# A change to a kernel

A Trainium2 kernel in raw Bass for eight cores. Each change is traced through the code before it is run; then its result is given, and at the end why.

## The inputs

From the reference program:

~~~python
kernel_name = 'mk_flamingo_gated_d1_seqx_r4_ea8c8d'
~~~

The reference program's inputs, by name, type and shape, before any split over the cores:

~~~text
x: float32 [8, 256, 1024]
ctx_4096: float32 [8, 256, 1024]
g_xattn: float32 [1]
g_ffn: float32 [1]
L0_ffn_rmsnorm_weight: float32 [1024]
L0_ffn_Wg: float32 [2752, 1024]
L0_ffn_Wu: float32 [2752, 1024]
L0_ffn_Wd: float32 [1024, 2752]
~~~

## The kernel

This version passes the check below. Parts that the changes do not touch are left out, as marked.

~~~python
import math
from contextlib import ExitStack
import concourse.bass as bass
from concourse import mybir
from concourse.alu_op_type import AluOpType as ALU
F32 = mybir.dt.float32
BF16 = mybir.dt.bfloat16
F16 = mybir.dt.float16
ACT = mybir.ActivationFunctionType
AX_X = mybir.AxisListType.X
AX_XY = mybir.AxisListType.XY
CORES = 8
P = 128
B, L, D, I = 8, 2 * P, 1024, 2752
HALF = D // 2
HEADS = HALF // P
NT = L // P
NK = D // P
NI = -(-I // P)
LAST = I - (NI - 1) * P
TOPK = int(2 * math.log(L))
MAGIC = 1.5 * 2.0 ** 23
HALF_MAGIC = 1536.0
LOW_MAGIC = MAGIC + 0x6600
QMAX = 127.0
TAKEN = -3.0e38
LN_EPS = 1e-5
RMS_EPS = 1e-6
assert 8 < TOPK < 16 and LAST == P // 2 and B == CORES
UNITS = NI + NK
WD_SLOTS = 3
SLOT_OF = [0, 1, 2, 3, 0, 1, 2, 3, 0, 1, 2, 3, 4, 5, 6, 7, 0, 1, 2, 3, 4, 5]
GU_SLOTS = 8
WD_RING = WD_SLOTS + 3
WD_OVER = 8
WD_SPLIT = 14 * P
LAST_SPLIT = 7 * P
WT_SLOTS = 14
WDT_SLOTS = 6
WORK_BANKS = 4
T_SLOTS = 4
C_FWD = 0
C_FWDS = 2 * P
C_FWDU = 4 * P
C_INV = 6 * P
C_AGG = C_INV + 4 * P
C_SUM = C_AGG + 4 * P
C_IDENT = C_SUM + P
C_END = C_IDENT + P
def dft_constants():
    import numpy as np
    t = np.arange(L, dtype=np.float64)[:, None]
    out = np.zeros((P, C_END), np.float64)
    for eo in range(2):
        f = (2 * np.arange(64) + eo)[None, :]
        re, im = np.cos(2 * np.pi * f * t / L), -np.sin(2 * np.pi * f * t / L)
        m = np.concatenate([re, im], axis=1)
# ... lines 58 to 60 left out
        u = m[:P].copy()
        u[P - 1] += m[P:].sum(axis=0)
        out[:, C_FWDU + eo * P:C_FWDU + (eo + 1) * P] = u
        out[:, C_FWDS + eo * P:C_FWDS + (eo + 1) * P] = np.roll(m[:P], 64, axis=1)
        lag = np.arange(L)[None, :]
        c = 2 * np.cos(2 * np.pi * f.T * lag / L) / L
        s = 2 * np.sin(2 * np.pi * f.T * lag / L) / L
# ... lines 68 to 78 left out
            out[:, C_INV + j * P:C_INV + (j + 1) * P] = m[:, :P]
            out[:, C_AGG + j * P:C_AGG + (j + 1) * P] = a[:, :P]
    out[0, C_SUM:C_SUM + P] = 1.0
    out[:, C_IDENT:C_END] = np.eye(P)
    return out.astype(np.float32)
def rows(i):
    return P if i < NI - 1 else LAST
def tiles_of(u):
    if u < NI - 1:
        return [(0, NK), (NK, 2 * NK)]
    if u == NI - 1:
        return [(0, NK)]
    return [(a, min(a + NK, NI)) for a in range(0, NI, NK)]
Q_AFTER = 12
RMS_LOAD = 9
DOWN_LOAD = 21
TRANSPOSED = []
for _u in range(UNITS):
    if _u == Q_AFTER:
        TRANSPOSED += [("q", t) for t in range(NT)]
    TRANSPOSED += [(_u, n) for n in range(len(tiles_of(_u)))]
PAIRS = NK // 2
WEIGHTS_AT = (1, 4)
ABREAST = 2
POOL_ADDS = 2
ROWS_AT = 2
def _two(*names):
    return [name + (i,) for name in names for i in range(2)]
WORK = (_two(("k", 0), ("ks", 0), ("q", 0)) + [("corr", 0, 1), ("corr", 0, 0)]
        + _two(("k", 1), ("u", 0), ("q", 1), ("u", 1), ("wt", 0)) + [("wf", 0, i) for i in range(4)]
        + [("corr", 1, 1), ("corr", 1, 0)] + [("agg", 0, 0)] + _two(("wt", 1),)
        + [("wf", 1, i) for i in range(4)] + [("agg", 0, 1), ("agg", 1, 0), ("agg", 1, 1)]
        + [("s",), None]
        + [("gu", i) for i in range(NI)]
        + [("rows", 0), ("mx",), ("rb",)] + [("down", c) for c in range(ROWS_AT)]
        + [("rows", 1)] + [("down", c) for c in range(ROWS_AT, PAIRS)] + [("last",)])
def work_use(*name):
    at = WORK.index(name)
    return at % WORK_BANKS, sum(WORK[n] is not None for n in range(at % WORK_BANKS, at, WORK_BANKS))
def transposed_before(u, n):
    return TRANSPOSED.index((u, n))
SCALED = [18, 20, 21, 22, 23, 24, 25, 26, 27, 28, 28]
TRANSPOSED_BY = [14, 16, 18, 20, 21, 22, 23, 23, 23, 23, 24]
ROUNDED = [(0, 0, 4), (0, 4, 8), (0, 8, 14), (0, 14, NI), (1, 0, 12), (1, 12, NI)]
def split(u):
    return WD_SPLIT if u < UNITS - 1 else LAST_SPLIT
def rounded_before(u):
    return 2 * u if u < NI else 2 * NI - 1 + u - NI
def program(nc, io, out):
    ctx = ExitStack()
    with ctx:
        def sb(name, shape, dt=F32):
            return ctx.enter_context(nc.sbuf_tensor(name, shape, dt))
        def sem(name):
            return ctx.enter_context(nc.semaphore(name))
        const = sb("const", [P, C_END])
        xl = sb("xl", [P, NT, D])
        raw = sb("raw", [P, WD_SLOTS * I])
        wT = sb("wT", [P, WT_SLOTS, 2, NK, P], BF16)
        ones = sb("ones", [P, P])
# ... lines 139 to 152 left out
        Z = sb("Z", [P, HEADS])
# ... lines 154 to 157 left out
        mv = cols[:, 48:52].rearrange("p (t k) -> p t k", t=NT)
        mv2 = cols[:, 52:56].rearrange("p (t k) -> p t k", t=NT)
        REGION = 24 * D
        region = sb("region", [P, REGION])
        taken = [0]
        def part(n):
            taken[0] += n
            assert taken[0] <= REGION
            return region[:, taken[0] - n:taken[0]]
        def quarters(ap):
            return ap.rearrange("p (k e c) -> p k e c", k=2, e=2)
        def halves(ap):
            return ap.rearrange("p (e c) -> p e c", e=2)
        def heads(ap):
            return ap.rearrange("p (n l) -> p n l", n=HEADS)
        ck = part(2 * D).rearrange("p (t d) -> p t d", t=NT)
        KS = [quarters(part(2 * D)) for _ in range(2)]
        US = [quarters(part(2 * D)) for _ in range(2)]
        PT, S1_0 = (quarters(part(2 * D)) for _ in range(2))
        folds = part(2 * D)
        qf, kf = halves(folds[:, 0:D]), halves(folds[:, D:2 * D])
        q_1 = qf
        S1, WS = [S1_0, PT], [halves(part(D)), halves(folds[:, 0:D])]
        qn = halves(part(D))
        CR = heads(part(D))
        R_room = part(D)
        R = heads(R_room)
        w_rms = ck[:, 0, :]
        W = heads(part(D))
        WT = halves(part(D))
        ODD = heads(part(HALF))
        taken[0] = 0
        GROUPS = [(0, 8), (8, 16), (16, 18), (18, 20)]
        hid = part((NI + len(GROUPS)) * L).rearrange("p (n l e) -> p n l e", l=L, e=2)
        q2_pairs = part(NI * L // 2).bitcast(BF16).rearrange("p (n l e) -> p n l e", l=L, e=2)
        wdT = part(WDT_SLOTS * NI * P // 2).bitcast(BF16).rearrange("p (s n d) -> p s n d", s=WDT_SLOTS, n=NI)
        more_raw = region[:, 4 * 2 * D:8 * 2 * D]
        U_room = part(max(NT * D, I))
        U = U_room[:, 0:NT * D].rearrange("p (t d) -> p t d", t=NT)
        qT = part(NK * L // 2).bitcast(BF16).rearrange("p (k l) -> p k l", k=NK)
        gs = [part(2 * L).rearrange("p (i l) -> p i l", i=2) for _ in range(2)]
        mx, sbc = part(L), part(L)
        dg = part(L).rearrange("p (t k) -> p t k", t=NT)
        dg2 = part(L).rearrange("p (t k) -> p t k", t=NT)
        def hidden_unit(i):
            return hid[:, i // 2, :, i % 2]
        wsd_rows = const[:, 0:NK * P].rearrange("p (j d) -> p j d", j=NK)
        dgw = const[:, NK * P:2 * NK * P].rearrange("p (j d) -> p j d", j=NK)
        o = gs
        work = ctx.enter_context(nc.psum_tensor("work", [P, WORK_BANKS, 512], F32))
        slots = ctx.enter_context(nc.psum_tensor("slots", [P, T_SLOTS, NK, P], F16))
        fwd_in = sem("fwd_in")
        fwds_in = sem("fwds_in")
        const_in = sem("const_in")
        agg_in = sem("agg_in")
        gate_in = sem("gate_in")
        rms_in = sem("rms_in")
        k_swapped = sem("k_swapped")
        u_swapped = [sem(f"u_swapped{h}") for h in range(2)]
        x_in = [[sem(f"x_in{t}_{c}") for c in range(2)] for t in range(NT)]
        ctx_in = [sem(f"ctx_in{h}") for h in range(2)]
        fold_done = [sem(f"fold_done{h}") for h in range(2)]
        gu_in = [sem(f"gu_in{n}") for n in range(GU_SLOTS)]
        wd_in = [sem(f"wd_in{n}") for n in range(WD_RING)]
        wsu_in = sem("wsu_in")
        result_out = sem("result_out")
        bank_full = [sem(f"bank_full{n}") for n in range(WORK_BANKS)]
        bank_free = [sem(f"bank_free{n}") for n in range(WORK_BANKS)]
        slot_full, slot_free = sem("slot_full"), sem("slot_free")
        set_up = sem("set_up")
        gate_done = sem("gate_done")
        row_max_done = sem("row_max_done")
        row_scale_done = sem("row_scale_done")
        row_inverse_done = sem("row_inverse_done")
        max_inverse_done = sem("max_inverse_done")
        rounded_by_pool = sem("rounded_by_pool")
        rest_rounded = sem("rest_rounded")
        stats_done = sem("stats_done")
        mean_done = sem("mean_done")
# ... lines 237 to 241 left out
        products_done = sem("products_done")
# ... lines 243 to 283 left out
        hidden_inverse_done = sem("hidden_inverse_done")
        out_scale_done = sem("out_scale_done")
        hidden_diag_done = sem("hidden_diag_done")
        hidden_scaled = sem("hidden_scaled")
        hidden_rounded = sem("hidden_rounded")
        row_diag_done = sem("row_diag_done")
        down_scaled = sem("down_scaled")
        out_done = sem("out_done")
        last_hidden_done = sem("last_hidden_done")
        ident = const[:, C_IDENT:C_END]
        def table(first, j):
            return const[:, first + j * P:first + (j + 1) * P]
        def low(ap):
            return ap.bitcast(F16).rearrange("p (n two) -> p n two", two=2)[:, :, 0]
        def raw_gu(u):
            at, n = (SLOT_OF[u] if SLOT_OF[u] < 4 else (SLOT_OF[u] + 2) % 4) * 2 * D, 2 if u < NI - 1 else 1
            room = raw if SLOT_OF[u] < 4 else more_raw
            return room[:, at:at + n * D].rearrange("p (g d) -> p g d", g=n)
        wT_room = wT[:, WD_OVER:WT_SLOTS].rearrange("p s g k d -> p (s g k d)").bitcast(F32)
        def raw_wd(j):
            room = j % WD_RING
            if room == 0:
                return U_room[:, 0:I]
            if room > WD_SLOTS:
                at = (room - WD_SLOTS - 1) * I
                return wT_room[:, at:at + I]
            at = (room - 1) * I
            return raw[:, at:at + I]
        def raw_range(u):
            if u < NI:
                at = SLOT_OF[u] * 2 * D
                return at, at + (2 * D if u < NI - 1 else D)
            at = ((u - NI) % WD_RING - 1) * I
            return at, at + I
        def raw_before(u):
            a0, a1 = raw_range(u)
            if u == NI:
                return TRANSPOSED.index(("q", NT - 1)) + 1
            if u < NI:
                over = [v for v in range(u) if SLOT_OF[v] == SLOT_OF[u]]
            else:
                room = (u - NI) % WD_RING
                over = [v for v in range(u) if v >= NI and (v - NI) % WD_RING == room or v < NI and SLOT_OF[v] < 4
                        and 1 <= room <= WD_SLOTS and raw_range(v)[0] < a1 and a0 < raw_range(v)[1]]
            return transposed_before(over[-1], len(tiles_of(over[-1])) - 1) + 1 if over else 0
        def loads_before(u):
            return sum(1 for v in range(u) if SLOT_OF[v] == SLOT_OF[u])
        def full(eng, *name):
            b, n = work_use(*name)
            eng.wait_ge(bank_full[b], n + 1)
            return work[:, b, :]
        def freed(*name):
            return bank_free[work_use(*name)[0]]
        def wait_emptied(eng, *name):
            b, n = work_use(*name)
            eng.wait_ge(bank_free[b], n + 1)
        x_d = io["x"].rearrange("(t p) d -> p t d", p=P)
        c_d = io["ctx"].rearrange("(t p) d -> p t d", p=P)
        wd_d = io["wd"].rearrange("(j p) i -> j p i", p=P)
        out_d = out.rearrange("(t p) d -> p t d", p=P)
        block = ctx.enter_context(nc.Block())
        @block.sync
        def _(sp):
            def load(u):
                if raw_before(u):
                    sp.wait_ge(slot_full, raw_before(u))
                if u < NI and SLOT_OF[u] >= 4 and not loads_before(u):
                    full(sp, "agg", min(SLOT_OF[u] - 4, 1), 1)
                if u < NI - 1:
                    sp.dma_start(raw_gu(u), io["wgu"][u]).then_inc(gu_in[SLOT_OF[u]], 16)
                elif u == NI - 1:
                    sp.dma_start(raw_gu(u)[:, 0, :], io["wgu_last"]).then_inc(gu_in[SLOT_OF[u]], 16)
                else:
                    j = u - NI
                    if j % WD_RING > WD_SLOTS:
                        full(sp, "gu", WT_SLOTS - 1)
                    sp.dma_start(raw_wd(j), wd_d[j]).then_inc(wd_in[j % WD_RING], 16)
            def swap_held(h):
                for i in range(2):
                    wait_emptied(sp, "u", h, i)
                last = ck[P - 1:P, 1, h * HALF:(h + 1) * HALF]
                for dst, src in ((US[h][64:P, 1], US[h][0:64, 0]), (US[h][1:64, 1], US[h][65:P, 0]),
                                 (US[h][0:1, 1, 1], US[h][64:65, 0, 1]),
                                 (US[h][0:1, 1, 0], last)):
                    sp.dma_start(dst, src).then_inc(u_swapped[h], 16)
            for h in range(2):
                c = slice(h * HALF, (h + 1) * HALF)
                sp.dma_start(ck[:, :, c], c_d[:, :, c]).then_inc(ctx_in[h], 16)
                if h == 0:
                    sp.dma_start(const[:, 0:C_FWDS], io["const"][:, 0:C_FWDS]).then_inc(fwd_in, 16)
                    for t in range(NT):
                        for half in range(2):
                            d = slice(half * HALF, (half + 1) * HALF)
                            sp.dma_start(xl[:, t, d], x_d[:, t, d]).then_inc(x_in[t][half], 16)
                    sp.dma_start(const[:, C_FWDS:C_FWDU], io["const"][:, C_FWDS:C_FWDU]).then_inc(fwds_in, 16)
                    load(0)
                    load(1)
                    for first, end in ((C_IDENT, C_END), (C_FWDU, C_AGG)):
                        sp.dma_start(const[:, first:end], io["const"][:, first:end]).then_inc(const_in, 16)
            for n, name in enumerate(("g_x", "g_f")):
                sp.dma_start(gates[:, n:n + 1], io[name].partition_broadcast(P)).then_inc(gate_in, 16)
            for u in range(2, RMS_LOAD):
                if u == 4:
                    sp.dma_start(const[:, C_AGG:C_IDENT], io["const"][:, C_AGG:C_IDENT]).then_inc(agg_in, 16)
                load(u)
                if u == 4:
                    swap_held(0)
            swap_held(1)
            sp.wait_ge(u_swapped[1], 64)
            sp.dma_start(w_rms, io["w_rms"].partition_broadcast(P)).then_inc(rms_in, 16)
            for u in [*range(RMS_LOAD, DOWN_LOAD), NI, *range(DOWN_LOAD, NI), *range(NI + 1, UNITS)]:
                load(u)
                if u == NI + 3:
                    sp.wait_ge(row_scale_done, NI)
                    sp.dma_start(wsu_last[0:LAST, :], ws[LAST:P, NI - 1, 0:1]).then_inc(wsu_in, 16)
            tiles = [(j, 0, NT) for j in range(PAIRS - 1)] + [(PAIRS - 1, t, t + 1) for t in range(NT)]
            for n, (j, t0, t1) in enumerate(tiles):
                sp.wait_ge(out_done, n + 1)
                c = slice(j * 2 * P, (j + 1) * 2 * P)
                sp.dma_start(out_d[:, t0:t1, c], xl[:, t0:t1, c]).then_inc(result_out, 16)
            sp.wait_ge(result_out, 16 * len(tiles))
        @block.gpsimd
        def _(pool):
            done = [0]
            def weights(end):
                for u in range(done[0], end):
                    n = 2 if u < NI - 1 else 1
                    pool.wait_ge(max_inverse_done, u + 1)
                    pool.tensor_scalar(rw[:, u, 0:n], ram[:, u, 0:n], QMAX, 1.0e8, ALU.mult, ALU.min).then_inc(row_inverse_done, 1)
                    pool.tensor_scalar(ws[:, u, 0:n], am[:, u, 0:n], 1.0 / QMAX, 1e-8, ALU.mult, ALU.max).then_inc(row_scale_done, 1)
                    pool.wait_ge(row_inverse_done, u + 1)
                    if u < NI:
                        for g in range(2 if u < NI - 1 else 1):
                            pool.tensor_scalar(raw_gu(u)[:, g, :], raw_gu(u)[:, g, :], rw[:, u, g:g + 1], LOW_MAGIC,
                                               ALU.mult, ALU.add).then_inc(rounded_by_pool, 1)
                    else:
                        t = raw_wd(u - NI)[:, 0:split(u)]
                        pool.tensor_scalar(t, t, rw[:, u, 0:1], LOW_MAGIC, ALU.mult, ALU.add).then_inc(rounded_by_pool, 1)
                done[0] = max(end, done[0])
            def fold_second():
                c = slice(HALF, D)
                pool.wait_ge(ctx_in[1], 16)
                for dst, src, reader in ((kf, ck[:, :, c], "ks"), (qf, qn, "q")):
                    if reader == "q":
                        pool.wait_ge(queries_done, 4)
                    full(pool, reader, 0, 1)
                    pool.tensor_tensor(dst[:, 0, :], src[:, 0, :], src[:, 1, :], ALU.add).then_inc(fold_done[1], 1)
                    pool.tensor_tensor(dst[:, 1, :], src[:, 0, :], src[:, 1, :], ALU.subtract).then_inc(fold_done[1], 1)
            def products():
                full(pool, "corr", 0, 0)
                for i in range(2):
                    wait_emptied(pool, "q", 1, i)
                for n in range(2):
                    if n == 0:
                        for i in range(2):
                            wait_emptied(pool, "k", 1, i)
                    else:
                        pool.wait_ge(k_swapped, 32)
                    pool.tensor_tensor(PT[:, n], q_1, KS[1][:, n], ALU.mult).then_inc(products_done, 1)
            def key_products(h):
                for i in range(2):
                    wait_emptied(pool, "wf", h, i)
                for k in range(2):
                    pool.tensor_tensor(KS[h][:, k], KS[h][:, k], WS[h], ALU.mult).then_inc(key_prod_done, 1)
            def held_products(h):
                for k in range(2):
                    pool.wait_ge(weighted_done, 2 * h + k + 1)
                    pool.tensor_tensor(US[h][:, k], US[h][:, k], WS[h], ALU.mult).then_inc(held_prod_done, 1)
            pool.memset(minus_half[:, :], -0.5).then_inc(set_up, 1)
            pool.memset(ones[:, :], 1.0).then_inc(set_up, 1)
            pool.wait_ge(set_up, 2)
            pool.wait_ge(var_done, 1)
            pool.tensor_tensor(rstd, veps, minus_half[:, :], ALU.pow).then_inc(rstd_done, 1)
            weights(1)
            fold_second()
            weights(3)
            products()
            weights(5)
            key_products(0)
            held_products(0)
            weights(8)
            key_products(1)
            held_products(1)
            weights(12)
            pool.wait_ge(var2_done, NT)
            pool.tensor_tensor(rstd2, veps2, minus_half[:, :], ALU.pow).then_inc(rstd2_done, 1)
            pool.wait_ge(x1_done, 4)
            pool.memset(hidden_unit(NI - 1), 0.0).then_inc(last_zeroed, 1)
            pool.wait_ge(mean_sq_eps_done, 1)
            pool.tensor_tensor(r2, ms2, minus_half[:, :], ALU.pow).then_inc(rms_root_done, 1)
            for p in range(NI // 2 - 1):
                weights(SCALED[p - 1] if p else Q_AFTER + 4)
                for i in (2 * p, 2 * p + 1):
                    wait_emptied(pool, "gu", i)
                    pool.wait_ge(silu_done, i + 1)
                    pool.tensor_tensor(hidden_unit(i), hidden_unit(i), gs[p % 2][:, i % 2, :], ALU.mult).then_inc(hidden_done, 1)
            weights(SCALED[-1])
            weights(UNITS)
            for j in range(POOL_ADDS):
                pool.wait_ge(down_scaled, 2 * (j + 1))
                c = slice(j * 2 * P, (j + 1) * 2 * P)
                pool.tensor_tensor(xl[:, :, c], xl[:, :, c], o[j % 2][:, :, :], ALU.add).then_inc(out_done, 1)
        @block.scalar
        def _(act):
            done = [0]
            def empty_slot(at, out_ap, src):
                act.wait_ge(slot_full, at + 1)
                act.activation(out_ap, src, ACT.Copy, bias=-HALF_MAGIC).then_inc(slot_free, 1)
            def weights(end):
                for u in range(done[0], end):
                    if WT_SLOTS <= u < NI:
                        b, n = work_use("gu", u - WT_SLOTS)
                        act.wait_ge(bank_full[b], n + 1)
                    j = u - NI
                    if j >= WDT_SLOTS:
                        b, n = work_use("down", (j - WDT_SLOTS) // 2)
                        act.wait_ge(bank_full[b], n + 1)
                    for n, (b0, b1) in enumerate(tiles_of(u)):
                        at = transposed_before(u, n)
                        dst = wT[:, u % WT_SLOTS, n] if u < NI else wdT[:, j % WDT_SLOTS, b0:b1, :]
                        empty_slot(at, dst, slots[:, at % T_SLOTS, 0:b1 - b0, :])
                done[0] = max(end, done[0])
            rounded = [NI]
            def round_down(end):
                for u in range(rounded[0], end):
                    act.wait_ge(row_inverse_done, u + 1)
                    t = raw_wd(u - NI)[:, split(u):I]
                    act.activation(t, t, ACT.Copy, bias=LOW_MAGIC, scale=rw[:, u, 0:1]).then_inc(rest_rounded, 1)
                rounded[0] = max(end, rounded[0])
            def normalise_second():
                act.wait_ge(fold_done[0], 4)
                for t in range(NT):
                    act.activation(qn[:, t, :], xl[:, t, HALF:D], ACT.Identity,
                                   bias=nmr[:, t:t + 1], scale=rstd[:, t:t + 1]).then_inc(queries_done, 1)
            def empty(out_ap, *name):
                act.activation(out_ap, full(act, *name), ACT.Copy).then_inc(freed(*name), 1)
            def keys(h):
                for i in range(2):
                    empty(KS[h][:, 0, i, :], "k", h, i)
                if h == 0:
                    for i in range(2):
                        empty(KS[h][:, 1, i, :], "ks", h, i)
            def swap_keys():
                for i in range(2):
                    wait_emptied(act, "k", 1, i)
                for to in (0, 64):
                    act.dma_start(KS[1][to:to + 64, 1], KS[1][64 - to:P - to, 0]).then_inc(k_swapped, 16)
            def held(h):
                for i in range(2):
                    empty(US[h][:, 0, i, :], "u", h, i)
            def odd(h):
                if h == 1:
                    act.wait_ge(corr_done, 2)
                act.activation(ODD[:, :, :], heads(full(act, "corr", h, 1)), ACT.Copy).then_inc(freed("corr", h, 1), 1)
            def exponents(h):
                act.wait_ge(nmax_done, h + 1)
                if h == 1:
                    full(act, "wt", 0, 1)
                for n in range(HEADS):
                    act.activation(W[:, n, :], CR[:, n, :], ACT.Exp, bias=nmax[:, n:n + 1]).then_inc(exp_done, 1)
            def normalise_weights(h):
                act.wait_ge(inverse_sum_done, h + 1)
                for n in range(HEADS):
                    act.activation(W[:, n, :], W[:, n, :], ACT.Copy, scale=rz[:, n:n + 1]).then_inc(weights_done, 1)
            def weight_spectra(h, step):
                if step == 0:
                    if h == 1:
                        full(act, "wf", 0, 3)
                    for i in range(2):
                        empty(WT[:, i, :], "wt", h, i)
                else:
                    for i in range(2):
                        empty(WS[h][:, i, :], "wf", h, i)
# ... lines 557 to 590 left out
            for t in range(NT):
                at = transposed_before("q", t)
                empty_slot(at, qT[:, :, t * P:(t + 1) * P], slots[:, at % T_SLOTS])
            act.activation(sbc, full(act, "s")[:, 0:L], ACT.Copy).then_inc(freed("s"), 1)
            def down_scale(j):
                act.wait_ge(row_scale_done, NI + j + 1)
                act.activation(dgw[:, j, :], ident, ACT.Copy, scale=ws[:, NI + j, 0:1]).then_inc(row_diag_done, 1)
            for p in range(NI // 2):
                weights((done[0] + TRANSPOSED_BY[p]) // 2)
                for i in (2 * p, 2 * p + 1):
                    act.wait_ge(gate_scaled, p + 1 if i < NI - 1 else p + 2)
                    n = rows(i)
                    t = gs[p % 2][0:n, i % 2, :]
# ... lines 604 to 616 left out
            def down_rows(n):
                empty(wsd_rows[:, n * NK // 2:(n + 1) * NK // 2, :], "rows", n)
# ... lines 619 to 622 left out
                down_scale(j)
            weights(UNITS)
            down_rows(1)
        @block.vector
        def _(dve):
            done = [0]
            def link(ins, s_, n):
                ins.then_inc(s_, 1)
                dve.wait_ge(s_, n)
            def largest_rows(u):
                if u < NI:
                    dve.wait_ge(gu_in[SLOT_OF[u]], 16 * (loads_before(u) + 1))
                    src = raw_gu(u)
                else:
                    j = u - NI
                    dve.wait_ge(wd_in[j % WD_RING], 16 * (j // WD_RING + 1))
                    src = raw_wd(j)
                n = 2 if u < NI - 1 else 1
                dve.tensor_reduce(am[:, u, 0:n], src, AX_X, ALU.max, apply_absolute_value=True).then_inc(row_max_done, 1)
            def inverse_maxima(u):
                n = 2 if u < NI - 1 else 1
                dve.wait_ge(row_max_done, u + 1)
                dve.reciprocal(ram[:, u, 0:n], am[:, u, 0:n]).then_inc(max_inverse_done, 1)
            def weights(end):
                for u in range(done[0], end):
                    largest_rows(u)
                    inverse_maxima(u)
                done[0] = max(end, done[0])
            def fold(dst, src, n):
                dve.tensor_tensor(dst[:, n, :], src[:, 0, :], src[:, 1, :],
                                  (ALU.add, ALU.subtract)[n]).then_inc(fold_done[0], 1)
            def products():
                for i in range(2):
                    full(dve, "q", 0, i)
                b = work_use("q", 0, 0)[0]
                queries = work[:, b:b + 2, :]
                for n in range(2):
                    for i in range(2):
                        wait_emptied(dve, ("k", "ks")[n], 0, i)
                    dve.tensor_tensor(PT[:, n], queries, KS[0][:, n], ALU.mult).then_inc(products_done, 1)
                dve.wait_ge(products_done, 2)
                for i in range(2):
                    dve.sem_inc(freed("q", 0, i), 1)
            def correlations(h):
                even = heads(full(dve, "corr", h, 0))
                wait_emptied(dve, "corr", h, 1)
                if h == 1:
                    dve.wait_ge(exp_done, HEADS)
                dve.tensor_tensor(CR[:, :, 0:P], even, ODD[:, :, :], ALU.add).then_inc(corr_done, 1)
                dve.tensor_tensor(CR[:, :, P:L], even, ODD[:, :, :], ALU.subtract).then_inc(corr_done, 1)
                dve.wait_ge(corr_done, 2 * (h + 1))
                dve.sem_inc(freed("corr", h, 0), 1)
            def largest(h):
                if h == 1:
                    dve.wait_ge(mask_done, HEADS)
                for n in range(HEADS):
                    dve.max(M1[:, n, :], CR[:, n, :]).then_inc(top8_done, 1)
                for n in range(HEADS):
                    dve.wait_ge(top8_done, HEADS * h + n + 1)
                    if n == HEADS - 1:
                        dve.tensor_scalar(nmax[:, :], M1[:, :, 0], -1.0, None, ALU.mult).then_inc(nmax_done, 1)
                    dve.match_replace(R[:, n, :], M1[:, n, :], CR[:, n, :], TAKEN).then_inc(taken8_done, 1)
                for n in range(HEADS):
                    dve.wait_ge(taken8_done, HEADS * h + n + 1)
                    dve.max(M2[:, n, :], R[:, n, :]).then_inc(top16_done, 1)
                dve.wait_ge(top16_done, HEADS * (h + 1))
                link(dve.memset(M2[:, :, TOPK - 8:8], TAKEN), pad_done, h + 1)
                for n in range(HEADS):
                    dve.match_replace(R[:, n, :], M2[:, n, :], R[:, n, :], TAKEN).then_inc(taken16_done, 1)
            def keep(h):
                for n in range(HEADS):
                    dve.wait_ge(taken16_done, HEADS * h + n + 1)
                    dve.wait_ge(exp_done, HEADS * h + n + 1)
                    dve.scalar_tensor_tensor(out=W[:, n, :], in0=R[:, n, :], scalar=-1.0e38, in1=W[:, n, :],
                                             op0=ALU.is_lt, op1=ALU.mult, accum_out=Z[:, n:n + 1]).then_inc(mask_done, 1)
                dve.wait_ge(mask_done, HEADS * (h + 1))
                if h == 1:
                    dve.wait_ge(weights_done, HEADS)
                dve.reciprocal(rz[:, :], Z[:, :]).then_inc(inverse_sum_done, 1)
            def weighted(h):
                dve.wait_ge(u_swapped[h], 64)
                for i in (2, 3):
                    full(dve, "wf", h, i)
                b = work_use("wf", h, 2)[0]
                spectrum = work[:, b:b + 2, :]
                for k in range(2):
                    dve.tensor_tensor(S1[h][:, k], US[h][:, k], spectrum, ALU.mult).then_inc(weighted_done, 1)
                dve.wait_ge(weighted_done, 2 * (h + 1))
                for i in (2, 3):
                    dve.sem_inc(freed("wf", h, i), 1)
            def residual(h, t):
                c = slice(h * HALF, (h + 1) * HALF)
                dve.wait_ge(gate_done, 1)
                dve.scalar_tensor_tensor(out=xl[:, t, c], in0=full(dve, "agg", h, t), scalar=tanhs[:, 0:1],
                                         in1=xl[:, t, c], op0=ALU.mult, op1=ALU.add).then_inc(x1_done, 1)
                dve.wait_ge(x1_done, 2 * h + t + 1)
                dve.sem_inc(freed("agg", h, t), 1)
                dve.bn_stats(bn[:, 1, t, h, :], xl[:, t, c]).then_inc(stats2_done, 1)
            dve.wait_ge(ctx_in[0], 16)
            for n in range(2):
                fold(kf, ck[:, :, 0:HALF], n)
            for t in range(NT):
                for c in range(2):
# ... lines 726 to 730 left out
            dve.wait_ge(mean_done, 2)
            dve.tensor_scalar(veps, mv[:, :, 1], LN_EPS, None, ALU.add).then_inc(var_done, 1)
            dve.wait_ge(rstd_done, 1)
            dve.scalar_tensor_tensor(out=nmr, in0=mv[:, :, 0], scalar=-1.0, in1=rstd,
                                     op0=ALU.mult, op1=ALU.mult).then_inc(shift_done, 1)
            dve.wait_ge(shift_done, 1)
            for t in range(NT):
                dve.tensor_scalar(qn[:, t, :], xl[:, t, 0:HALF], rstd[:, t:t + 1], nmr[:, t:t + 1], ALU.mult,
                                  ALU.add).then_inc(queries_done, 1)
            dve.wait_ge(queries_done, 2)
            for n in range(2):
                fold(qf, qn, n)
            weights(1)
            products()
            weights(3)
            correlations(0)
            largest(0)
            keep(0)
            weights(7)
            weighted(0)
            correlations(1)
            largest(1)
            keep(1)
            residual(0, 0)
            weights(9)
            weighted(1)
            residual(0, 1)
            weights(12)
            def normalised(t):
                dve.wait_ge(stats2_done, NT + t + 1)
                dve.bn_aggr(mv2[:, t, :], bn[:, 1, t, :, :]).then_inc(mean2_done, 1)
                dve.wait_ge(mean2_done, t + 1)
                dve.tensor_scalar(veps2[:, t:t + 1], mv2[:, t, 1:2], LN_EPS, None, ALU.add).then_inc(var2_done, 1)
                dve.scalar_tensor_tensor(out=U[:, t, :], in0=xl[:, t, :], scalar=mv2[:, t, 0:1], in1=w_rms,
                                         op0=ALU.subtract, op1=ALU.mult).then_inc(centred_done, 1)
            def largest_token(t):
                dve.wait_ge(centred_done, t + 1)
                dve.tensor_reduce(amx[:, t:t + 1], U[:, t, :], AX_X, ALU.max, apply_absolute_value=True).then_inc(token_max_done, 1)
            dve.wait_ge(rms_in, 16)
            residual(1, 0)
            normalised(0)
            largest_token(0)
            residual(1, 1)
            normalised(1)
            dve.wait_ge(rstd2_done, 1)
            link(dve.tensor_tensor(rr2, rstd2, rstd2, ALU.mult), rstd2_sq_done, 1)
            link(dve.tensor_tensor(ms, rr2, mv2[:, :, 1], ALU.mult), mean_sq_done, 1)
            dve.tensor_scalar(ms2, ms, RMS_EPS, None, ALU.add).then_inc(mean_sq_eps_done, 1)
            largest_token(1)
            dve.wait_ge(rms_root_done, 1)
# ... lines 781 to 785 left out
            dve.tensor_tensor(sc, a, rs, ALU.mult).then_inc(round_scale_done, 1)
            dve.tensor_scalar(s_127, s, 1.0 / QMAX, None, ALU.mult).then_inc(scale_127_done, 1)
            weights(Q_AFTER + 4)
            def gate(p):
                for i in (2 * p, 2 * p + 1):
                    full(dve, "gu", i)
                if p == 0:
                    wait_emptied(dve, "s")
                if p >= 2:
                    dve.wait_ge(hidden_done, 2 * (p - 1))
                b = work_use("gu", 2 * p)[0]
                dve.tensor_tensor(gs[p % 2][:, :, :], work[:, b:b + 2, 0:L],
                                  sbc.unsqueeze(1).broadcast_to([P, 2, L]), ALU.mult).then_inc(gate_scaled, 1)
            def last_gate(i):
                n, p = rows(i), i // 2
                bank = full(dve, "gu", i)
                dve.wait_ge(hidden_done, 2 * (p - 1))
                dve.tensor_tensor(gs[p % 2][0:n, i % 2, :], bank[0:n, 0:L], sbc[0:n, :], ALU.mult).then_inc(gate_scaled, 1)
# ... lines 804 to 813 left out
            def largest_of_group(p):
                for g, (g0, g1) in enumerate(GROUPS):
                    if g1 == 2 * p:
                        dve.wait_ge(hidden_done, g1)
                        dve.tensor_reduce(hidden_unit(NI + g), hid[:, g0 // 2:g1 // 2].rearrange("p n l e -> p l n e"),
                                          AX_XY, ALU.max,
                                          apply_absolute_value=True).then_inc(group_done, 1)
# ... lines 821 to 849 left out
            for n, (t, g0, g1) in enumerate(ROUNDED):
# ... lines 851 to 856 left out
                if n == len(ROUNDED) - 1:
                    dve.sem_inc(freed("rb"), 1)
                dve.tensor_scalar(q2_pairs[:, g0 // 2:g1 // 2, c].rearrange("p n l e -> p n (l e)"), part_of, MAGIC, -MAGIC, ALU.add, ALU.add).then_inc(hidden_rounded, 1)
            def scale_down(j, t, bank):
                dve.scalar_tensor_tensor(out=o[j % 2][:, t, :], in0=bank[:, t * 2 * P:(t + 1) * 2 * P],
                                         scalar=s2g[:, t:t + 1], in1=wsd_rows[:, 2 * j:2 * j + 2, :].rearrange("p j d -> p (j d)"),
                                         op0=ALU.mult, op1=ALU.mult).then_inc(down_scaled, 1)
            def add(j, t0, t1):
                c = slice(j * 2 * P, (j + 1) * 2 * P)
                dve.tensor_tensor(xl[:, t0:t1, c], xl[:, t0:t1, c], o[j % 2][:, t0:t1, :], ALU.add).then_inc(out_done, 1)
# ... lines 867 to 889 left out
        def _(pe):
            done = [0]
            def use(*name):
                b, n = work_use(*name)
                if n:
                    pe.wait_ge(bank_free[b], n)
                return work[:, b, :]
            def filled(mm, *name):
                mm.then_inc(bank_full[work_use(*name)[0]], 1)
            def slot(u, n):
                at = transposed_before(u, n)
                if at >= T_SLOTS:
                    pe.wait_ge(slot_free, at - T_SLOTS + 1)
                return slots[:, at % T_SLOTS]
            def weights(end):
                for u in range(done[0], end):
                    for n, (b0, b1) in enumerate(tiles_of(u)):
                        dst = slot(u, n)
                        for blk in range(b0, b1):
                            if u < NI:
                                if blk == b0:
                                    pe.wait_ge(rounded_by_pool, rounded_before(u) + n + 1)
                                src = raw_gu(u)[:, n, (blk - b0) * P:(blk - b0 + 1) * P]
                                mm = pe.transpose(dst[:, blk - b0, :], low(src), ident16[:, :])
                            else:
                                if blk == 0:
                                    pe.wait_ge(rounded_by_pool, rounded_before(u) + 1)
                                if blk == split(u) // P:
                                    pe.wait_ge(rest_rounded, u - NI + 1)
                                r = rows(blk)
                                mm = pe.transpose(dst[0:r, blk - b0, :], low(raw_wd(u - NI)[:, blk * P:blk * P + r]),
                                                  ident16[:, :])
                        mm.then_inc(slot_full, 1)
                done[0] = max(end, done[0])
            def spectrum(name, first, src, h):
                for i in range(2):
                    filled(pe.matmul(use(name, h, i), table(first, i), src[:, i, :], start=True, stop=True), name, h, i)
            def spectra(h):
                pe.wait_ge(fold_done[h], 2)
                spectrum("k", C_FWD, kf, h)
                if h == 0:
                    pe.wait_ge(fwds_in, 16)
                    spectrum("ks", C_FWDS, kf, h)
                else:
                    held(0)
                pe.wait_ge(fold_done[h], 4)
                spectrum("q", C_FWD, qf, h)
            def held(h):
                last = ck[:, 1, h * HALF:(h + 1) * HALF].unsqueeze(1).broadcast_to([P, 2, HALF])
                spectrum("u", C_FWDU, last, h)
            def correlations(h):
                pe.wait_ge(products_done, 2 * (h + 1))
                for eo in (1, 0):
                    bank = heads(use("corr", h, eo))
                    for n in range(HEADS):
                        for kind in range(2):
                            mm = pe.matmul(bank[:, n, :], PT[:, kind, eo, n * P:(n + 1) * P], table(C_INV, 2 * kind + eo),
                                           start=(kind == 0), stop=(kind == 1))
                    filled(mm, "corr", h, eo)
            def weight_transposes(h):
                pe.wait_ge(weights_done, HEADS * (h + 1))
                for half in range(2):
                    bank = use("wt", h, half)
                    for n in range(HEADS):
                        mm = pe.transpose(bank[:, n * P:(n + 1) * P], W[:, n, half * P:(half + 1) * P], ident)
                    filled(mm, "wt", h, half)
            def weight_spectra(h):
                for i in range(4):
                    if i % 2 == 0:
                        wait_emptied(pe, "wt", h, i // 2)
                    filled(pe.matmul(use("wf", h, i), table(C_FWD, i % 2), WT[:, i // 2, :], start=True, stop=True),
                           "wf", h, i)
            def aggregate(h, t):
                bank = use("agg", h, t)
                if t == 0:
                    pe.wait_ge(weighted_done, 2 * (h + 1))
                    for j in range(4):
                        pe.matmul(bank, table(C_AGG, j), S1[h][:, j // 2, j % 2, :], start=(j == 0), stop=False)
                    pe.wait_ge(key_prod_done, 2 * (h + 1))
                    for j in range(4):
                        mm = pe.matmul(bank, table(C_AGG, j), KS[h][:, j // 2, j % 2, :], start=False, stop=(j == 3))
                else:
                    pe.wait_ge(held_prod_done, 2 * (h + 1))
                    for j in range(4):
                        pe.matmul(bank, table(C_AGG, j), US[h][:, j // 2, j % 2, :], start=(j == 0), stop=False)
                    mm = pe.matmul(bank, const[:, C_SUM:C_SUM + P], S1[h][:, 1, 0, :], start=False, stop=True)
                filled(mm, "agg", h, t)
            pe.wait_ge(fwd_in, 16)
            spectra(0)
            pe.wait_ge(const_in, 32)
            pe.wait_ge(ident_done, 1)
            weights(1)
            correlations(0)
            spectra(1)
            weights(3)
            held(1)
            weight_transposes(0)
            weight_spectra(0)
            weights(4)
            correlations(1)
            weights(5)
            pe.wait_ge(agg_in, 16)
            aggregate(0, 0)
            weights(7)
            weight_transposes(1)
            weight_spectra(1)
            aggregate(0, 1)
            weights(8)
            aggregate(1, 0)
            aggregate(1, 1)
            weights(Q_AFTER)
            pe.wait_ge(set_up, 2)
            for t in range(NT):
                dst = slot("q", t)
                pe.wait_ge(tokens_rounded, t + 1)
                for k in range(NK):
                    mm = pe.transpose(dst[:, k, :], low(U[:, t, k * P:(k + 1) * P]), ident16[:, :])
                mm.then_inc(slot_full, 1)
            pe.wait_ge(token_diag_done, 2)
            filled(pe.matmul(use("s")[:, 0:L], ones[:, :], dg[:, :, :], start=True, stop=True), "s")
            def gate_up(i):
                n = rows(i)
# ... lines 1012 to 1014 left out
                for g in range(2):
                    for k in range(NK):
                        if i < NI - 1:
                            w = wT[:, i % WT_SLOTS, g, k, :]
                        else:
                            w = wT[:, i % WT_SLOTS, 0, k, g * LAST:(g + 1) * LAST]
                        mm = pe.matmul(bank[0:n, g * L:(g + 1) * L], w, qT[:, k, :], start=(k == 0), stop=(k == NK - 1))
                filled(mm, "gu", i)
            weights(Q_AFTER + 1)
            for i in range(NI):
                gate_up(i)
                weights(TRANSPOSED_BY[i // 2] if i % 2 else (done[0] + TRANSPOSED_BY[i // 2]) // 2)
            def down_scales(n):
                pe.wait_ge(row_diag_done, (n + 1) * NK // 2)
                filled(pe.matmul(use("rows", n), ones[:, :], dgw[:, n * NK // 2:(n + 1) * NK // 2, :],
                                 start=True, stop=True), "rows", n)
# ... lines 1031 to 1040 left out
            def down(c, t, i0=0, i1=NI):
                b, _ = work_use("down", c) if (c, t) != (PAIRS - 1, NT - 1) else work_use("last")
                at = 2 * c % WDT_SLOTS
                for i in range(i0, i1):
                    n = rows(i)
                    mm = pe.matmul(work[:, b, t * 2 * P:(t + 1) * 2 * P], q2_pairs[0:n, i // 2, t * P:(t + 1) * P, i % 2],
                                   wdT[0:n, at:at + 2, i, :], start=(i == 0), stop=(i == NI - 1))
                return mm
            def down_pair_there(c):
                use("down", c)
                u = NI + 2 * c + 1
                pe.wait_ge(slot_free, transposed_before(u, len(tiles_of(u)) - 1) + 1)
# ... lines 1053 to 1074 left out
INPUTS = {"x": "x", "ctx": "ctx_4096", "g_x": "g_xattn", "g_f": "g_ffn", "w_rms": "L0_ffn_rmsnorm_weight",
          "wd": "L0_ffn_Wd"}
def kernel(**inputs):
# ... lines 1078 to 1091 left out
    io = {k[3:]: nc.dram_tensor(k, a.shape, mybir.dt.from_np(a.dtype), kind="ExternalInput").ap()
          for k, a in maps[0].items()}
    out = nc.dram_tensor("out", (L, D), F32, kind="ExternalOutput").ap()
# ... lines 1095 to 1098 left out
~~~

## The check

Each version is built for the chip and then run in the instruction-level simulator with its race detector on. The run must end, and the outputs must be finite and agree with the reference within bounds. A version can fail by a data race, a semaphore race, a deadlock, NaN or inf, wrong values, a read of memory that it has not written, or a refusal by the build. The simulator fills memory that was never written with NaN and refuses most reads of bytes that still belong to an earlier tile.

## Change 1, to the kernel above

~~~diff
--- before.py
+++ after.py
@@ -31,7 +31,8 @@
 WD_SLOTS = 3
 SLOT_OF = [0, 1, 2, 3, 0, 1, 2, 3, 0, 1, 2, 3, 4, 5, 6, 7, 0, 1, 2, 3, 4, 5]
 GU_SLOTS = 8
-WD_RING = WD_SLOTS + 3
+WD_ROOM = [0, 1, 2, 3, 4, 5, 6, 1]
+WD_ROOMS = 7
 WD_OVER = 8
 WD_SPLIT = 14 * P
 LAST_SPLIT = 7 * P
@@ -91,7 +92,7 @@
     return [(a, min(a + NK, NI)) for a in range(0, NI, NK)]
 Q_AFTER = 12
 RMS_LOAD = 9
-DOWN_LOAD = 21
+DOWN_LOAD = 20
 TRANSPOSED = []
 for _u in range(UNITS):
     if _u == Q_AFTER:
@@ -106,9 +107,8 @@
     return [name + (i,) for name in names for i in range(2)]
 WORK = (_two(("k", 0), ("ks", 0), ("q", 0)) + [("corr", 0, 1), ("corr", 0, 0)]
         + _two(("k", 1), ("u", 0), ("q", 1), ("u", 1), ("wt", 0)) + [("wf", 0, i) for i in range(4)]
-        + [("corr", 1, 1), ("corr", 1, 0)] + [("agg", 0, 0)] + _two(("wt", 1),)
-        + [("wf", 1, i) for i in range(4)] + [("agg", 0, 1), ("agg", 1, 0), ("agg", 1, 1)]
-        + [("s",), None]
+        + [("corr", 1, 1), ("corr", 1, 0)] + [("agg", 0, 0), ("agg", 0, 1)] + _two(("wt", 1),)
+        + [("wf", 1, i) for i in range(4)] + [("agg", 1, 0), ("agg", 1, 1)] + [("s",), None]
         + [("gu", i) for i in range(NI)]
         + [("rows", 0), ("mx",), ("rb",)] + [("down", c) for c in range(ROWS_AT)]
         + [("rows", 1)] + [("down", c) for c in range(ROWS_AT, PAIRS)] + [("last",)])
@@ -170,18 +170,20 @@
             return ap.rearrange("p (e c) -> p e c", e=2)
         def heads(ap):
             return ap.rearrange("p (n l) -> p n l", n=HEADS)
+        EXTRA_AT = (NI + 4) * L + NI * L // 2
         ck = part(2 * D).rearrange("p (t d) -> p t d", t=NT)
-        KS = [quarters(part(2 * D)) for _ in range(2)]
-        US = [quarters(part(2 * D)) for _ in range(2)]
-        PT, S1_0 = (quarters(part(2 * D)) for _ in range(2))
+        KS_1, US_1, PT = (quarters(part(2 * D)) for _ in range(3))
+        CR = heads(part(D))
+        assert taken[0] <= EXTRA_AT
+        taken[0] = EXTRA_AT
+        KS_0, US_0, S1_0 = (quarters(part(2 * D)) for _ in range(3))
         folds = part(2 * D)
+        KS, US = [KS_0, KS_1], [US_0, US_1]
         qf, kf = halves(folds[:, 0:D]), halves(folds[:, D:2 * D])
         q_1 = qf
-        S1, WS = [S1_0, PT], [halves(part(D)), halves(folds[:, 0:D])]
+        S1, WS = [S1_0, PT], [halves(folds[:, 0:D]), halves(part(D))]
         qn = halves(part(D))
-        CR = heads(part(D))
-        R_room = part(D)
-        R = heads(R_room)
+        R = heads(part(D))
         w_rms = ck[:, 0, :]
         W = heads(part(D))
         WT = halves(part(D))
@@ -189,9 +191,10 @@
         taken[0] = 0
         GROUPS = [(0, 8), (8, 16), (16, 18), (18, 20)]
         hid = part((NI + len(GROUPS)) * L).rearrange("p (n l e) -> p n l e", l=L, e=2)
-        q2_pairs = part(NI * L // 2).bitcast(BF16).rearrange("p (n l e) -> p n l e", l=L, e=2)
+        q2_room = part(NI * L // 2)
+        q2_pairs = q2_room.bitcast(BF16).rearrange("p (n l e) -> p n l e", l=L, e=2)
         wdT = part(WDT_SLOTS * NI * P // 2).bitcast(BF16).rearrange("p (s n d) -> p s n d", s=WDT_SLOTS, n=NI)
-        more_raw = region[:, 4 * 2 * D:8 * 2 * D]
+        more_raw = region[:, EXTRA_AT:EXTRA_AT + 4 * 2 * D]
         U_room = part(max(NT * D, I))
         U = U_room[:, 0:NT * D].rearrange("p (t d) -> p t d", t=NT)
         qT = part(NK * L // 2).bitcast(BF16).rearrange("p (k l) -> p k l", k=NK)
@@ -218,7 +221,7 @@
         ctx_in = [sem(f"ctx_in{h}") for h in range(2)]
         fold_done = [sem(f"fold_done{h}") for h in range(2)]
         gu_in = [sem(f"gu_in{n}") for n in range(GU_SLOTS)]
-        wd_in = [sem(f"wd_in{n}") for n in range(WD_RING)]
+        wd_in = [sem(f"wd_in{n}") for n in range(WD_ROOMS)]
         wsu_in = sem("wsu_in")
         result_out = sem("result_out")
         bank_full = [sem(f"bank_full{n}") for n in range(WORK_BANKS)]
@@ -296,38 +299,42 @@
         def low(ap):
             return ap.bitcast(F16).rearrange("p (n two) -> p n two", two=2)[:, :, 0]
         def raw_gu(u):
-            at, n = (SLOT_OF[u] if SLOT_OF[u] < 4 else (SLOT_OF[u] + 2) % 4) * 2 * D, 2 if u < NI - 1 else 1
+            at, n = SLOT_OF[u] % 4 * 2 * D, 2 if u < NI - 1 else 1
             room = raw if SLOT_OF[u] < 4 else more_raw
             return room[:, at:at + n * D].rearrange("p (g d) -> p g d", g=n)
         wT_room = wT[:, WD_OVER:WT_SLOTS].rearrange("p s g k d -> p (s g k d)").bitcast(F32)
         def raw_wd(j):
-            room = j % WD_RING
+            room = WD_ROOM[j]
             if room == 0:
+                return q2_room[:, 0:I]
+            if room == 1:
                 return U_room[:, 0:I]
-            if room > WD_SLOTS:
-                at = (room - WD_SLOTS - 1) * I
+            if room > 4:
+                at = (room - 5) * I
                 return wT_room[:, at:at + I]
-            at = (room - 1) * I
+            at = (room - 2) * I
             return raw[:, at:at + I]
         def raw_range(u):
             if u < NI:
                 at = SLOT_OF[u] * 2 * D
                 return at, at + (2 * D if u < NI - 1 else D)
-            at = ((u - NI) % WD_RING - 1) * I
+            at = (WD_ROOM[u - NI] - 2) * I
             return at, at + I
         def raw_before(u):
             a0, a1 = raw_range(u)
-            if u == NI:
+            if u == NI + 1:
                 return TRANSPOSED.index(("q", NT - 1)) + 1
             if u < NI:
                 over = [v for v in range(u) if SLOT_OF[v] == SLOT_OF[u]]
+            elif 2 <= WD_ROOM[u - NI] <= 4:
+                over = [v for v in range(NI) if SLOT_OF[v] < 4 and raw_range(v)[0] < a1 and a0 < raw_range(v)[1]]
             else:
-                room = (u - NI) % WD_RING
-                over = [v for v in range(u) if v >= NI and (v - NI) % WD_RING == room or v < NI and SLOT_OF[v] < 4
-                        and 1 <= room <= WD_SLOTS and raw_range(v)[0] < a1 and a0 < raw_range(v)[1]]
+                over = [v for v in range(NI, u) if WD_ROOM[v - NI] == WD_ROOM[u - NI]]
             return transposed_before(over[-1], len(tiles_of(over[-1])) - 1) + 1 if over else 0
         def loads_before(u):
-            return sum(1 for v in range(u) if SLOT_OF[v] == SLOT_OF[u])
+            if u < NI:
+                return sum(1 for v in range(u) if SLOT_OF[v] == SLOT_OF[u])
+            return WD_ROOM[:u - NI].count(WD_ROOM[u - NI])
         def full(eng, *name):
             b, n = work_use(*name)
             eng.wait_ge(bank_full[b], n + 1)
@@ -348,16 +355,18 @@
                 if raw_before(u):
                     sp.wait_ge(slot_full, raw_before(u))
                 if u < NI and SLOT_OF[u] >= 4 and not loads_before(u):
-                    full(sp, "agg", min(SLOT_OF[u] - 4, 1), 1)
+                    full(sp, "agg", 0, 1)
                 if u < NI - 1:
                     sp.dma_start(raw_gu(u), io["wgu"][u]).then_inc(gu_in[SLOT_OF[u]], 16)
                 elif u == NI - 1:
                     sp.dma_start(raw_gu(u)[:, 0, :], io["wgu_last"]).then_inc(gu_in[SLOT_OF[u]], 16)
                 else:
                     j = u - NI
-                    if j % WD_RING > WD_SLOTS:
+                    if WD_ROOM[j] == 0:
+                        full(sp, "agg", 1, 1)
+                    if WD_ROOM[j] > 4:
                         full(sp, "gu", WT_SLOTS - 1)
-                    sp.dma_start(raw_wd(j), wd_d[j]).then_inc(wd_in[j % WD_RING], 16)
+                    sp.dma_start(raw_wd(j), wd_d[j]).then_inc(wd_in[WD_ROOM[j]], 16)
             def swap_held(h):
                 for i in range(2):
                     wait_emptied(sp, "u", h, i)
@@ -464,9 +473,10 @@
             weights(8)
             key_products(1)
             held_products(1)
-            weights(12)
+            weights(Q_AFTER - 1)
             pool.wait_ge(var2_done, NT)
             pool.tensor_tensor(rstd2, veps2, minus_half[:, :], ALU.pow).then_inc(rstd2_done, 1)
+            weights(Q_AFTER)
             pool.wait_ge(x1_done, 4)
             pool.memset(hidden_unit(NI - 1), 0.0).then_inc(last_zeroed, 1)
             pool.wait_ge(mean_sq_eps_done, 1)
@@ -635,7 +645,7 @@
                     src = raw_gu(u)
                 else:
                     j = u - NI
-                    dve.wait_ge(wd_in[j % WD_RING], 16 * (j // WD_RING + 1))
+                    dve.wait_ge(wd_in[WD_ROOM[j]], 16 * (loads_before(u) + 1))
                     src = raw_wd(j)
                 n = 2 if u < NI - 1 else 1
                 dve.tensor_reduce(am[:, u, 0:n], src, AX_X, ALU.max, apply_absolute_value=True).then_inc(row_max_done, 1)
@@ -752,9 +762,9 @@
             largest(1)
             keep(1)
             residual(0, 0)
+            residual(0, 1)
             weights(9)
             weighted(1)
-            residual(0, 1)
             weights(12)
             def normalised(t):
                 dve.wait_ge(stats2_done, NT + t + 1)
@@ -990,10 +1000,9 @@
             weights(5)
             pe.wait_ge(agg_in, 16)
             aggregate(0, 0)
-            weights(7)
+            aggregate(0, 1)
             weight_transposes(1)
             weight_spectra(1)
-            aggregate(0, 1)
             weights(8)
             aggregate(1, 0)
             aggregate(1, 1)
~~~

### Trace

1. The diff in order:
 - `WD_RING` gives way to `WD_ROOM = [0,1,2,3,4,5,6,1]` and seven rooms. `DOWN_LOAD` becomes 20.
 - `WORK` moves `("agg",0,1)` to directly after `("agg",0,0)`.
 - The first region layout is reordered around `EXTRA_AT`, and `WS` swaps its two rooms.
 - `q2_room` is named, and `more_raw` starts at `EXTRA_AT`.
 - `wd_in` gets seven semaphores. `raw_gu`, `raw_wd`, `raw_range`, `raw_before` and `loads_before` follow the rooms.
 - SP loads of slots 4 to 7 wait for agg 0,1. Room 0 waits for agg 1,1.
 - Pool splits `weights(12)` around `rstd2`.
 - DVE waits on `wd_in` by room and moves `residual(0, 1)` ahead of `weights(9)`.
 - PE drops `weights(7)` and moves `aggregate(0, 1)` up.

2. Constants: NI = 22, UNITS = 30, L = 256, D = 1024, I = 2752. `EXTRA_AT` = 26*256 + 22*128 = 6656 + 2816 = 9472.
 First layout, in fp32 columns: ck 0-2048, KS_1 to 4096, US_1 to 6144, PT to 8192, CR to 9216. Then KS_0 9472-11520, US_0 to 13568, S1_0 to 15616, folds to 17664, WS[1] 17664-18688, qn to 19712, R to 20736, W to 21760, WT to 22784, ODD to 23296.
 Both layouts stay under 24576, so the asserts hold.

3. Second layout: hid 0-6656, q2_room 6656-9472, wdT 8448 wide to 17920, U_room 17920-20672, qT to 21696, gs to 22720, mx and sbc to 23232, dg and dg2 to 23744. `more_raw` is 9472-17664, exactly KS_0, US_0, S1_0 and folds.

4. Banks. Indices are now corr 1,1 = 22, corr 1,0 = 23, agg 0,0 = 24 (bank 0), agg 0,1 = 25 (bank 1), wt 1 = 26, 27 (banks 2, 3), wf 1 = 28..31 (banks 0..3), agg 1 = 32, 33, s = 34.
 `weighted(1)` reads `work[:, b:b + 2, :]` with b = 2, so banks 2 and 3 are in range. wf 1,0 needs agg 0,0 freed and wf 1,1 needs agg 0,1 freed. Both residuals now precede `weighted(1)` on DVE, so no cycle arises there.

5. Can DVE `weights(9)` or `weights(12)` starve? Unit 8 needs unit 4 transposed, which PE `weights(5)` does. Units 9..11 need 5..7, done by PE `weights(8)` after `weight_spectra(1)`. That needs no later DVE work, since wf 1,2 and 1,3 find banks 2 and 3 freed by the wt 1 empties. Pool has max_inverse_done for unit 7 from DVE `weights(9)`. The printed queues progress. Scalar's place for its own `weights(...)` calls is in left-out lines and cannot be settled.

6. Do loads into slots 4..7 overwrite live data? SP waits `full(sp, "agg", 0, 1)`. PE fills that bank after `aggregate(0, 0)` has read KS_0 and S1_0 and after `held_prod_done` 2, hence after Pool's last read of WS[0] in folds. US_0 is read by that same aggregate. This closes.

7. Down rooms. j = 0 goes to 6656-9472, over PT and CR. S1[1] = PT is last read by `aggregate(1, 1)`, and `full(sp, "agg", 1, 1)` covers it. j = 1 waits for the q transposes that read U. j = 7 shares room 1 and waits for unit 23 to be transposed. `loads_before(29)` = 1 gives a wait for 32 on `wd_in[1]`. Rooms 5 and 6 need 5504 of the 6144 columns in `wT_room`. These close.

8. WS[0] now shares folds with `q_1`. Pool `products()` reads `q_1`. Scalar writes WS[0] after wf 0,i is full. PE reaches wf 0 after `weights(3)`, which needs only Pool work ahead of `products()`, and PE's wait for products_done 4 comes later, in `correlations(1)`. No printed line orders the two, but the Scalar sequence here is left out, so this remains only a possible overlap.

9. WS[1] has moved to 17664-18688. Who else touches those columns? U_room begins at 17920, so `U[:, 0, :]` is 17920-18944. The overlap is 17920-18688: half of WS[1]'s first row of 512 and all of its second.
 The last reader of WS[1] is Pool: `held_products(1)` runs `pool.tensor_tensor(US[h][:, k], US[h][:, k], WS[h], ALU.mult).then_inc(held_prod_done, 1)` twice, raising held_prod_done to 3 and 4.
 The first writer of U is DVE: `normalised(0)` writes `out=U[:, t, :]`.

10. Is that write after held_prod_done 4? DVE runs `dve.wait_ge(rms_in, 16)`, `residual(1, 0)`, `normalised(0)`. The residual waits for agg 1,0 to be full.
 PE's `aggregate(1, 0)` has t == 0, so it waits weighted_done 4 and key_prod_done 4 and reads S1[1] and KS[1]. Only the t == 1 branch waits `held_prod_done`, which is `aggregate(1, 1)`, and DVE meets that bank in `residual(1, 1)`, after the write.

11. Could another chain close it?
 - rms_in comes from SP after u_swapped[1] and loads up to unit 8, none behind `held_products(1)`.
 - stats2_done 3 and mean2_done 1 are DVE's own.
 - DVE `weights(12)` needs unit 7 transposed, hence Pool `weights(8)`, which sits before `key_products(1)` in Pool's queue.
 - Scalar frees of wf 1 do not wait for Pool.

 Once `key_products(1)` has finished, Pool's two held products and the PE, residual, `normalised(0)` path therefore run in parallel with no edge.

12. Was this overlap there before? WS[1] was folds[0:D] at 14336-15360, clear of U at 17920. The old WS[0] ended at 17408. The hazard is new. The Trainium skill's overview says engines are independent and synchronise only through semaphores, so program positions on Pool and DVE give no order.

13. How close in time? Each held product covers 1024 elements per partition with two inputs. By the Trainium skill's GPSIMD page, at about 2.6 cycles per element, that is over 2 us each and more than 4 us for both. The competing path is eight matmuls (four before the key wait), one 512-wide residual, bn_stats, bn_aggr and a small op. The two are of similar length, so a real overlap is plausible, and a detector that works from ordering sees it whatever the timing.

14. Remaining edits. Pool moving `rstd2` before unit 11 needs var2_done 2. DVE reaches that after `weights(12)` and agg 1,1, whose Pool inputs come earlier, so there is no cycle. `hidden_unit(21)` lies inside US_1 and its memset waits x1_done 4. These close.

15. Weighing: the unordered read of WS[1] by Pool against DVE's write of `U[:, 0, :]` follows from printed lines alone. The WS[0]/`q_1` pair is a second candidate of the same kind. Scalar's unseen order leaves a smaller chance of a hang. The forecast is a data race on SBUF columns 17920-18688 of the region.

Verdict before the run: it fails with a data race (chance of passing: 12 in 100).

### Result

The version failed with a data race.

~~~text
RaceCondition: Single-core race (core 0)
WRITE(region) without proper synchronization with prior op READ(region) which is Pool instruction #26, but this WRITE is only synchronized with Pool instructions through #24.
Prior Instruction I-188 :  PL TensorTensor wait:S[k_swapped]>=32 out=[dt.float32@region_set+7168:[[24576, 128], [1, 1024]]] in=[dt.float32@region_set+15616:[[24576, 128], [1, 1024]], dt.float32@region_set+3072:[[24576, 128], [1, 1024]]] op=AluOpType.mult  update:S[products_done]++1
Current Instruction I-494 : ACT Activation wait:S[bank_full2]>=5 out=[dt.float32@region_set+15616:[[24576, 128], [1, 512]]] in=[dt.float32@work_set+1024:[[2048, 128], [1, 512]], 0, 1, 0] func=ActivationFunctionType.Copy  update:S[bank_free2]++1
~~~

## Trying a fix

Step 8 named this pair. The prior operation is Pool #26, `products()` with n = 1, reading `q_1` at 15616; the current one is ACT writing `WS[0]` there, ordered only through #24. Step 9's overlap is the same slip: `WS[1]` needs a room clear of `U`.

~~~diff
--- before.py
+++ after.py
@@ -182,7 +182,8 @@
         qf, kf = halves(folds[:, 0:D]), halves(folds[:, D:2 * D])
         q_1 = qf
-        S1, WS = [S1_0, PT], [halves(folds[:, 0:D]), halves(part(D))]
+        S1, WS_0 = [S1_0, PT], halves(part(D))
         qn = halves(part(D))
         R = heads(part(D))
+        WS = [WS_0, halves(part(D))]
         w_rms = ck[:, 0, :]
         W = heads(part(D))
~~~

`WS[0]` gets 17664-18688, away from `q_1`; its reads end before agg 0,1 and so before `U`. `WS[1]` gets 20736-21760, first rewritten as `qT`, after `aggregate(1, 1)` waited for held_prod_done 4. `W`, `WT` and `ODD` move up by 1024, ending at 24320 of 24576; `WT` now meets `dg`, whose writer is likely later. The larger risk is Scalar's left-out order against the dropped `weights(7)` on PE, which could hang. Chance of passing: 70 in 100.

The patched version passed the check.

The pass confirms the new rooms for `WS[0]` and `WS[1]` (not run on a chip). The patch cures both overlaps by address, adds no wait, and keeps the change; it uses 1024 more columns. "first rewritten as `qT`" holds only up to 21696: the last 64 columns of `WS[1]` go to `gs`, also written after `aggregate(1, 1)`. That `dg` comes later than `WT` was a guess at left-out lines; the moved `WT`, 22784-23808, also meets `mx`, `sbc` and `dg2`, which the try did not name. Neither move was tested alone.

## Why change 1 failed

The rule, from the Trainium skill's overview, is that engines synchronise only through semaphores, so a bank that PE has filled says nothing about a Pool read that neither PE nor Scalar has waited for, directly or through another engine's wait. In the starting kernel `WS[0]` had its own room, and `WS[1]` shared the queries' room safely: its spectra follow PE's wait for four `products_done` in `correlations(1)`. That `WS[1]` also lay clear of `U`. Change 1 put `WS[0]` in the queries' room instead, and PE fills wf 0 before that wait, so nothing holds Scalar's write behind `products()`. On a chip the Scalar write could replace queries that Pool has yet to read.

The trace in hindsight. The outcome was right, but steps 9 to 13 and 15 put `WS[1]` against `U[:, 0, :]` first, while the reported pair is step 8's. Step 8 left it at a "possible overlap" because Scalar's sequence is left out; the message settles that doubt.

The pair of steps 9 to 12 also appears unordered in the failing version, though no run shows it. The patched version lacks it: `WS[1]` now starts at 20736, beyond `U_room`, which ends at 20672. Step 7's range for `j = 0` ends too high: the load fills `q2_room[:, 0:I]`, columns 6656-9408, and nothing turns on it. Steps 5 and 15 leave progress partly to Scalar's unprinted order, and the passing run shows no hang there.

To carry over. When two buffers swap rooms in a hand-made overlay, redo the ordering proof for each new tenant: a wait that protected the second-half write to a shared room need not come before the first-half write.
